# A change to a kernel

A Trainium2 kernel in raw Bass. Each change is traced through the code before it is run; then its result is given, and at the end why.

## The inputs

The reference program's inputs, by name, type and shape:

~~~text
L0_attn_hidden_states: float32 [2, 512, 256]
L0_attn_w_qkv: float32 [768, 256]
L0_attn_w_o: float32 [256, 256]
L0_ffn_wq: float32 [256, 2048]
L0_ffn_bq: float32 [2048]
L0_ffn_wk: float32 [256, 2048]
L0_ffn_bk: float32 [2048]
L0_ffn_wv: float32 [256, 2048]
L0_ffn_bv: float32 [2048]
L0_ffn_wo: float32 [2048, 256]
L0_ffn_bo: float32 [256]
L0_ffn_ln1_w: float32 [256]
L0_ffn_ln1_b: float32 [256]
L0_ffn_ln2_w: float32 [256]
L0_ffn_ln2_b: float32 [256]
L0_ffn_w_gate: float32 [256, 4]
L0_ffn_we1: float32 [4, 256, 256]
L0_ffn_be1: float32 [4, 256]
L0_ffn_we2: float32 [4, 256, 256]
L0_ffn_be2: float32 [4, 256]
L1_attn_norm_w: float32 [256]
L1_attn_in_proj_w: float32 [1024, 256]
L1_attn_conv_w: float32 [512, 1, 4]
L1_attn_conv_b: float32 [512]
L1_attn_x_proj_w: float32 [33, 512]
L1_attn_dt_w: float32 [512, 1]
L1_attn_dt_b: float32 [512]
L1_attn_A_log: float32 [512, 16]
L1_attn_D_param: float32 [512]
L1_attn_out_proj_w: float32 [256, 512]
L1_ffn_Wr: float32 [256, 8]
L1_ffn_Wg: float32 [8, 256, 256]
L1_ffn_Wu: float32 [8, 256, 256]
L1_ffn_Wd: float32 [8, 256, 256]
~~~

## The kernel

This version passes the check below. Parts that the changes do not touch are left out, as marked.

~~~python
from contextlib import ExitStack
import concourse.bass as bass
from concourse import mybir
ALU = mybir.AluOpType
ACT = mybir.ActivationFunctionType
AX = mybir.AxisListType
F32 = mybir.dt.float32
F32R = mybir.dt.float32r
BF16 = mybir.dt.bfloat16
U32 = mybir.dt.uint32
ds = bass.ds
P = 128
D = 256
KD = D // P
T = 1024
NT = T // P
B = 2
S = T // B
QT = S // P
EPS = 1e-5
A_H, A_HD = 16, 16
A_G = 4
A_GROUPS = A_H // A_G
A_STEPS = B * A_G * QT
B_H, B_HD = 16, 128
# ... lines 26 to 29 left out
DI = 512
KI = DI // P
NS = 16
TAPS = 4
class Order:
    def __init__(self, eng, sem, base=0):
        self.eng, self.sem, self.base, self.n = eng, sem, base, 0
    def mark(self, ins):
        ins.then_inc(self.sem, 1)
        self.n += 1
    def sync(self, behind=0):
        self.eng.wait_ge(self.sem, self.base + (self.n - behind))
def build_program(nc, a, out):
    top = ExitStack()
    with top:
        def sb(name, shape, dt=F32, ctx=top):
            return ctx.enter_context(nc.sbuf_tensor(name, shape, dt))
        sems = {}
        def sem(name):
            if name not in sems:
                sems[name] = top.enter_context(nc.semaphore(name))
            return sems[name]
        psum = top.enter_context(nc.psum_tensor("psum", [P, 8, 512], F32))
        bank = [psum[:, i, :] for i in range(8)]
        ident = sb("ident", [P, P])
# ... lines 55 to 58 left out
        res = sb("res", [P, NT, D])
        pre = sb("pre", [P, NT, D])
        nrm = sb("nrm", [P, NT, D])
        xT = sb("xT", [P, KD, T])
        xh, xl = sb("xh", [P, KD, T], F32R), sb("xl", [P, KD, T], F32R)
# ... lines 64 to 71 left out
        rmsw = sb("rmsw", [P, KD])
# ... lines 73 to 88 left out
        def norm_stats(v, own, t, src):
            own.mark(v.bn_stats(stats[:, t, :], src[:, t, :]))
            own.sync()
            own.mark(v.bn_aggr(mv[:, t, :], stats[:, t, :]))
        def norm_apply(v, own, k, src, dst, ready=None):
# ... lines 94 to 106 left out
        def transpose_tokens(pe, src, src_ready, done, kt_n=KD, base=0):
# ... lines 108 to 114 left out
        def evac_transposed(eng, which, done, ready, scale=None, bias=None):
            for half in range(2):
                eng.wait_ge(done, half * KD + which + 1)
                src = bank[half * KD + which][:, :]
                dst = xT[:, which, half * S:(half + 1) * S]
                w = scale[:, which:which + 1] if scale is not None else 1.0
                b = bias[:, which:which + 1] if bias is not None else 0.0
                if which == 0:
                    ins = eng.activation(dst, src, ACT.Identity, bias=b, scale=w)
                elif scale is None:
                    ins = eng.tensor_copy(dst, src)
                else:
                    ins = eng.tensor_scalar(dst, src, w, b, ALU.mult, ALU.add)
                ins.then_inc(ready, 1)
        lay = ExitStack()
        with lay:
# ... lines 131 to 144 left out
            HALF = A_STEPS // B
# ... lines 146 to 149 left out
            with nc.Block() as blk:
# ... lines 151 to 156 left out
                                         a["xT"][kt * P:(kt + 1) * P, half * S:(half + 1) * S]).then_inc(sem(f"a_x{half}"), 16)
# ... lines 158 to 169 left out
                def _(pe):
# ... lines 171 to 214 left out
                    def weigh(g, e):
                        b, i = e // QT, e % QT
                        wait_taken(g, A_G * e + A_G - 2)
                        wait_taken(g, A_G * e + A_G - 1)
# ... lines 219 to 225 stand in the diff
                                                val[b][:, j, 32 * h:32 * h + 32],
# ... lines 227 to 276 left out
                    with pe.Fori(0, A_GROUPS - 1) as g:
# ... lines 278 to 287 stand in the diff
                            ins = pe.matmul(bank[t % 4][:, 0:D], attT[:, g, t * P:(t + 1) * P], wo[:, g, :],
                                            start=(g == 0), stop=(g == A_GROUPS - 1))
# ... lines 290 to 293 left out
                def _(act):
# ... lines 295 to 298 left out
                    def group(g, last):
                        for s in range(A_STEPS + 2):
                            if s < A_STEPS:
# ... lines 302 to 305 left out
                                act.activation(pr[s % 3][:, 0:w], sc[s % 3][:, 0:w], ACT.Exp, bias=nmax[:, s:s + 1],
                                               scale=1.0, accum_out=ssum[:, s:s + 1]).then_inc(sem("a_exp"), 1)
                            if s == A_STEPS and not last:
                                take(qT[0][:, :], g * 5 + 5, q_scale)
                            if s >= 2 and on_act(s - 2):
                                w = (step(s - 2)[1] + 1) * P
                                act.wait_ge(sem("a_turned"), g * A_STEPS + (s - 1))
                                act.activation(prT[(s - 2) % (2 * A_G)][:, 0:w], tp[s % 2][:, 0:w],
                                               ACT.Copy).then_inc(sem("a_prT_act"), 1)
                            if s == HALF + 4:
                                take(rT[:, :], g * 5 + 4)
                            if s == A_STEPS and not last:
# ... lines 318 to 324 stand in the diff
                    take(qT[1][:, :], 3, q_scale)
                    with act.Fori(0, A_GROUPS - 1) as g:
# ... lines 327 to 329 left out
                    evac_transposed(act, 0, sem("a_turn2"), sem("a_xT"), ln1w, ln1b)
                @blk.vector
                def _(v):
# ... lines 333 to 342 left out
                    def widen(g, b):
                        cols = slice(b * HALF, (b + 1) * HALF)
# ... lines 345 to 353 left out
                                        rT[:, :], ALU.mult).then_inc(sem("a_out"), 1)
                    def group(g, last):
# ... lines 356 to 373 left out
                        if not last:
                            take_keys(1, g * 3 + 5)
# ... lines 376 to 381 stand in the diff
                    take(val[1][:, :, :].rearrange("p t d -> p (t d)"), 3)
                    with v.Fori(0, A_GROUPS - 1) as g:
# ... lines 384 to 406 left out
        lay = ExitStack()
        with lay:
# ... lines 409 to 426 left out
            with nc.Block() as blk:
# ... lines 428 to 445 left out
                def _(pe):
# ... lines 447 to 476 left out
                    def turn(h, s):
# ... lines 478 to 480 left out
                        for j in range(s % QT + 1):
                            ins = pe.transpose(tp[s % 2][:, j * P:(j + 1) * P], pr[s % 3][:, j * P:(j + 1) * P],
                                               ident[:, :])
                        ins.then_inc(sem("b_turned"), 1)
# ... lines 485 to 491 stand in the diff
                        ins.then_inc(sem("b_weighed"), 1)
                    def head(h, last):
# ... lines 494 to 511 left out
                    with pe.Fori(0, B_H - 1) as h:
# ... lines 513 to 519 stand in the diff
                        for h in range(B_H):
                            ins = pe.matmul(bank[t % 4][:, 0:D], attT[:, h, t * P:(t + 1) * P], wo[:, h, :],
# ... lines 522 to 526 left out
                def _(act):
# ... lines 528 to 531 left out
                                       ACT.Identity, bias=bv[:, ds(h, 1)]).then_inc(sem("b_out"), 1)
                    def head(h, last):
# ... lines 534 to 537 left out
                        for s in range(B_STEPS + 2):
                            if s < B_STEPS:
# ... lines 540 to 543 left out
                                act.activation(pr[s % 3][:, 0:w], sc[s % 3][:, 0:w], ACT.Exp, bias=nmax[:, s:s + 1],
                                               scale=1.0, accum_out=ssum[:, s:s + 1]).then_inc(sem("b_exp"), 1)
                            if s >= 2:
                                b, i = (s - 2) // QT, (s - 2) % QT
                                act.wait_ge(sem("b_turned"), h * B_STEPS + (s - 1))
                                act.activation(prT[b][:, 0:i + 1, i * P:(i + 1) * P],
                                               tp[s % 2][:, 0:(i + 1) * P].rearrange("p (j q) -> p j q", q=P),
                                               ACT.Copy).then_inc(sem("b_prT"), 1)
# ... lines 552 to 557 stand in the diff
                    evac_transposed(act, 0, sem("b_turn2"), sem("b_xT"), ln2w, ln2b)
                @blk.vector
                def _(v):
                    own = Order(v, sem("v_own_b"))
                    half = P // 2
# ... lines 563 to 623 left out
        def mixture(tag, experts, gated, init, k_norm):
# ... lines 625 to 628 left out
            with lay:
# ... lines 630 to 637 left out
                acc = sb(name + "acc", [P, NT, D], ctx=lay)
# ... lines 639 to 647 left out
                with nc.Block() as blk:
                    @blk.sync
                    def _(sp):
                        sp.dma_start(wr[:, :, :], a[name + "wr"].rearrange("(k p) e -> p k e", p=P)).then_inc(sem(name + "wr"), 16)
# ... lines 652 to 657 stand in the diff
                                sp.wait_ge(sem(name + "w_lo"), i * 4 + (k - 3))
# ... lines 659 to 683 left out
                                    pe.wait_ge(sem(name + "acc"), t - 3)
                                pe.matmul(down[t % 4][:, 0:D], combT[:, t * P:(t + 1) * P], b2[:, :],
                                          start=True, stop=True).then_inc(sem(name + "bias"), 1)
# ... lines 687 to 713 left out
                                    pe.wait_ge(sem(name + "acc"), i * (2 * NT) + (NT * (k + 1) + t - 3))
# ... lines 715 to 725 left out
                    def _(act):
# ... lines 727 to 743 left out
                        def pair(i, first=False, last=False):
                            for k in range(2):
# ... lines 746 to 755 left out
                                else:
                                    for mt in range(KF):
# ... lines 758 to 760 left out
                                        act.activation(hid[mt][:, :],
                                                       psum[:, 2 * mt:2 * mt + 2, :].rearrange("p b s -> p (b s)"), ACT.Gelu,
                                                       bias=b1[:, mt, ds(i * 2 + k, 1)]).then_inc(sem(name + "hid"), 1)
# ... lines 764 to 778 left out
                        pair(0, first=True, last=(pairs == 1))
                        if pairs > 2:
# ... lines 781 to 786 stand in the diff
                        pe8 = probs8[:, :, 0:experts]
                        def wide(x, n=experts):
# ... lines 789 to 849 left out
                        def split(i, n, src):
# ... lines 851 to 855 left out
                            v.tensor_tensor(hid_l[k][:, mt, c * S:(c + 1) * S], src, hi.bitcast(F32),
                                            ALU.subtract).then_inc(sem(name + "hid_lo"), 1)
                        route_shift()
                        for c in range(B):
                            half = slice(c * S, (c + 1) * S)
# ... lines 861 to 867 stand in the diff
                                    split(i, n, hid[n % 2][:, 0:S])
                                    if first and n == 0:
                                        route_softmax()
                                    if first and n == 1:
                                        route_top()
                                    if first and n == 2:
                                        route_weights()
                                    if first and n == 3:
                                        init(v, own, acc, down, sem(name + "bias"), sem(name + "acc"))
                            else:
                                if first:
                                    route_softmax()
                                    route_top()
                                for n in range(8):
                                    split(i, n, hid[n // 2 % 2][:, n % 2 * S:(n % 2 + 1) * S])
                                    if first and n == 5:
                                        route_weights()
                                if first:
                                    init(v, own, acc, down, sem(name + "bias"), sem(name + "acc"))
                            for k in range(2):
                                for t in range(NT):
                                    v.wait_ge(sem(name + "down"), i * (2 * NT) + (NT * k + t + 1))
                                    v.wait_ge(sem(name + "acc"), i * (2 * NT) + (NT * k + t + 1))
# ... lines 891 to 902 stand in the diff
                        def split_up(i, k):
                            pool.wait_ge(sem(name + "w_hi"), i * 4 + (1 + k))
                            pool.tensor_tensor(wup_l[k][:, :, :, :], up_in[k][:, 0:n_up, :, :],
                                               wup_h[k][:, :, :, :].bitcast(F32),
                                               ALU.subtract).then_inc(sem(name + "w_lo"), 1)
# ... lines 908 to 912 left out
                        def pair(i, last=False):
                            for k in range(2):
                                split_down(i, k)
                            if not last:
                                for k in range(2):
                                    split_up(i + 1, k)
# ... lines 919 to 924 left out
                        if k_norm == 7:
                            dst = out.rearrange("b s d -> (b s) d").rearrange("(t p) d -> p t d", p=P)
                            for half in range(2):
                                pool.wait_ge(sem(name + "normed"), 4 * (half + 1))
                                pool.dma_start(dst[:, 4 * half:4 * half + 4, :],
                                               res[:, 4 * half:4 * half + 4, :]).then_inc(sem("stored"), 16)
                            pool.wait_ge(sem("stored"), 32)
        def init_b(v, own, acc, down, bias, ready):
            for t in range(NT):
                own.mark(v.tensor_tensor(acc[:, t, :], res[:, t, :], pre[:, t, :], ALU.add))
            for t in range(NT):
# ... lines 936 to 953 stand in the diff
            dt = xin
            du = sb("c_du", [P, KI, T], ctx=lay)
            conv = [sb(f"c_conv{i}", [P, B, S], ctx=lay) for i in range(2)]
            bc_f = sb("c_bc_f", [2 * NS, T], ctx=lay)
# ... lines 958 to 1009 stand in the diff
                                  start=True, stop=True).then_inc(sem("c_bb"), 1)
                        pe.matmul(cb[u][:, :], sel[:, ds(n + NS, 1), :].rearrange("p a m -> p (a m)"), cols_b,
                                  start=True, stop=True).then_inc(sem("c_cb"), 1)
                    def total(b, n, stop=False):
                        for m in range(KI):
                            pe.wait_ge(sem("c_hc"), n * KI + (b * NS * KI + KI + m + 1))
                            pe.matmul(yacc[m][:, :], ident[:, :], hc[m][:, :], start=False,
                                      stop=stop).then_inc(sem("c_sum"), 1)
                    def two(b, j, last):
                        for u in range(2):
                            total(b, j * 2 + u, last and u == 1)
# ... lines 1021 to 1030 stand in the diff
                        spread(b, 0, 0)
# ... lines 1032 to 1034 left out
                                      stop=False).then_inc(sem("c_sum"), 1)
# ... lines 1036 to 1042 stand in the diff
                            pe.wait_ge(sem("c_pre"), t - 3)
# ... lines 1044 to 1047 left out
                    pe.wait_ge(sem("c_pre"), NT)
# ... lines 1049 to 1079 stand in the diff
                    def two(b, j, last):
                        for u in range(2):
                            for m in range(KI):
                                act.wait_ge(sem("c_scan"), j * (2 * KI) + (b * NS * KI + KI * u + m + 1))
                                act.wait_ge(sem("c_nega"), 1)
# ... lines 1085 to 1096 stand in the diff
                        two(b, NS // 2 - 1, True)
                    evac_transposed(act, 0, sem("c_turn2"), sem("c_xT2"))
# ... lines 1099 to 1119 stand in the diff
                        own.mark(v.tensor_scalar(conv[m % 2][:, :, :], xin[:, m, :, 0:S], cw[:, m, 0:1], cols[:, CB, m:m + 1],
                                                 ALU.mult, ALU.add))
                        for k in range(1, TAPS):
                            own.sync()
                            ins = v.scalar_tensor_tensor(out=conv[m % 2][:, :, :], in0=xin[:, m, :, k:k + S],
                                                         scalar=cw[:, m, k:k + 1], in1=conv[m % 2][:, :, :],
                                                         op0=ALU.mult, op1=ALU.add)
                            if k < TAPS - 1:
# ... lines 1128 to 1174 stand in the diff
                    def times_c(b, n, m, u):
                        done = b * NS * KI + m + 1
                        v.wait_ge(sem("c_scan"), n * KI + (KI + done))
                        if m == 0:
                            v.wait_ge(sem("c_cb"), n + (b * NS + 1))
                        v.wait_ge(sem("c_sum"), n * KI + (b * (NS + 1) * KI + m + 1))
                        v.tensor_tensor(hc[m][:, :], st[m][:, :], cb[u][:, :], ALU.mult).then_inc(sem("c_hc"), 1)
# ... lines 1182 to 1189 left out
                    for b in range(B):
                        with v.Fori(0, NS // 2) as j:
# ... lines 1192 to 1197 stand in the diff
                        v.wait_ge(sem("c_oproj"), t + 1)
                        v.scalar_tensor_tensor(out=pre[:, t, :], in0=res[:, t, :], scalar=2.0,
                                               in1=bank[t % 4][:, 0:D], op0=ALU.mult,
                                               op1=ALU.add).then_inc(sem("c_pre"), 1)
                        v.wait_ge(sem("c_pre"), t + 1)
                        norm_stats(v, own, t, pre)
                    norm_apply(v, own, 6, pre, res, sem("c_res"))
# ... lines 1205 to 1219 stand in the diff
                    pool_rstd(pool, 6)
        def init_d(v, own, acc, down, bias, ready):
            for t in range(NT):
                v.tensor_copy(acc[:, t, :], res[:, t, :]).then_inc(ready, 1)
        mixture("d", MOE_D, True, init_d, 7)
def kernel(**inputs):
# ... lines 1226 to 1235 left out
    def put(name, v):
        arrays["in_" + name] = np.ascontiguousarray(v)
# ... lines 1238 to 1246 left out
    sel = np.zeros((P, 2 * NS, P), f32)
# ... lines 1248 to 1277 left out
    put("m_b1", x["L0_ffn_be1"].reshape(MOE_B, KF, P).transpose(2, 1, 0))
# ... lines 1279 to 1286 stand in the diff
                            by_part(x["L1_attn_dt_b"]), by_part(x["L1_attn_D_param"])], 1))
# ... lines 1288 to 1298 left out
~~~

## The check

Each version is built for the chip and then run in the instruction-level simulator with its race detector on. The run must end, and the outputs must be finite and agree with the reference within bounds. A version can fail by a data race, a semaphore race, a deadlock, NaN or inf, wrong values, a read of memory that it has not written, or a refusal by the build. The simulator fills memory that was never written with NaN and refuses most reads of bytes that still belong to an earlier tile.

## Change 1, to the kernel above

~~~diff
--- before.py
+++ after.py
@@ -219,7 +219,7 @@
                         if i == 0:
                             pe.wait_ge(sem("a_x0_out"), g * 5 + 2)
                             pe.wait_ge(sem("a_x1_out"), g * 3 + 3)
-                            pe.wait_ge(sem("a_out"), g * 2 + b)
+                            pe.wait_ge(sem("a_out"), g * 2 + (b + 1))
                         for j in range(i + 1):
                             for h in range(A_G):
                                 ins = pe.matmul(ob[32 * h:32 * h + 32, i * P:(i + 1) * P],
@@ -278,10 +278,10 @@
                         group(g, False)
                     group(A_GROUPS - 1, True)
                     pe.wait_ge(sem("a_wo"), 16)
-                    pe.wait_ge(sem("a_out"), 2 * A_GROUPS - 1)
+                    pe.wait_ge(sem("a_out"), 2 * A_GROUPS)
                     for t in range(NT):
                         if t == QT:
-                            pe.wait_ge(sem("a_out"), 2 * A_GROUPS)
+                            pe.wait_ge(sem("a_out"), 2 * A_GROUPS + 1)
                         if t >= 4:
                             pe.wait_ge(sem("a_pre"), t - 3)
                         for g in range(A_GROUPS):
@@ -318,7 +318,7 @@
                                 take(val[0][:, :, :].rearrange("p t d -> p (t d)"), g * 5 + 6)
                         if not last:
                             take(qT[1][:, :], g * 5 + 7, q_scale)
-                        act.wait_ge(sem("a_out"), g * 2 + 1)
+                        act.wait_ge(sem("a_out"), g * 2 + 2)
                         take(rT[:, :], g * 5 + (5 if last else 8))
                     take(qT[0][:, :], 1, q_scale)
                     take(val[0][:, :, :].rearrange("p t d -> p (t d)"), 2)
@@ -376,6 +376,7 @@
                             take(val[1][:, :, :].rearrange("p t d -> p (t d)"), g * 3 + 6)
                         results(g, 1, g * 5 + (5 if last else 8))
                     v.memset(power[:, :], -0.5).then_inc(sem("power"), 1)
+                    v.sem_inc(sem("a_out"), 1)
                     v.wait_ge(sem("a_zeroed"), 2)
                     take_keys(0, 1)
                     take_keys(1, 2)
@@ -485,7 +486,7 @@
                     def weigh(h, b):
                         pe.wait_ge(sem("b_prT"), h * B_STEPS + QT * (b + 1))
                         pe.wait_ge(sem("b_val"), h * 2 + (b + 1))
-                        pe.wait_ge(sem("b_out"), h * 2 + b)
+                        pe.wait_ge(sem("b_out"), h * 2 + (b + 1))
                         for j in range(QT):
                             ins = pe.matmul(ob[:, j * P:S], val[:, b * QT + j, :], prT[b][:, j, j * P:S],
                                             start=(j == 0), stop=(j == QT - 1))
@@ -513,7 +514,7 @@
                         head(h, False)
                     head(B_H - 1, True)
                     pe.wait_ge(sem("b_wo"), 16)
-                    pe.wait_ge(sem("b_out"), 2 * B_H)
+                    pe.wait_ge(sem("b_out"), 2 * B_H + 1)
                     for t in range(NT):
                         if t >= 4:
                             pe.wait_ge(sem("b_h"), t - 3)
@@ -552,6 +553,7 @@
                             if s == QT + 3:
                                 out_head(h, 0)
                         out_head(h, 1)
+                    act.sem_inc(sem("b_out"), 1)
                     with act.Fori(0, B_H - 1) as h:
                         head(h, False)
                     head(B_H - 1, True)
@@ -652,6 +654,8 @@
                         if not gated:
                             sp.dma_start(b1[:, :, :], a[name + "b1"]).then_inc(sem(name + "b1"), 16)
                             sp.dma_start(b2[:, :], a[name + "b2"]).then_inc(sem(name + "b2"), 16)
+                        if tag == "m":
+                            load_state_space(sp)
                         with sp.Fori(1, pairs) as i:
                             for k in range(2):
                                 src = a[name + "wup"][ds(i * 2 + k, 1), :, :, :, :].rearrange("a p c k n -> p (a c k) n")
@@ -781,6 +785,11 @@
                             with act.Fori(1, pairs - 1) as i:
                                 pair(i)
                         pair(pairs - 1, last=True)
+                        if tag == "m":
+                            for t in range(NT):
+                                act.wait_ge(sem(name + "normed"), t + 1)
+                                act.activation(pre[:, t, :], res[:, t, :], ACT.Square,
+                                               accum_out=ssq[:, t:t + 1]).then_inc(sem("c_ssq"), 1)
                     @blk.vector
                     def _(v):
                         own = Order(v, sem("v_own_" + tag))
@@ -861,7 +870,7 @@
                             v.wait_ge(sem("x_hi_" + tag), c + 1)
                             v.tensor_tensor(xl[:, :, half], xT[:, :, half], xh[:, :, half].bitcast(F32),
                                             ALU.subtract).then_inc(sem("x_lo_" + tag), 1)
-                        def pair(i, first=False):
+                        def pair(i, first=False, last=False):
                             if gated:
                                 for n in range(8):
                                     product(i, n)
@@ -891,12 +900,14 @@
                                     v.scalar_tensor_tensor(out=acc[:, t, :], in0=down[t % 4][:, 0:D],
                                                            scalar=comb[:, t, ds(i * 2 + k, 1)], in1=acc[:, t, :],
                                                            op0=ALU.mult, op1=ALU.add).then_inc(sem(name + "acc"), 1)
+                                    if last and k == 1:
+                                        v.wait_ge(sem(name + "acc"), i * (2 * NT) + (NT * (k + 1) + t + 1))
+                                        norm_stats(v, own, t, acc)
                         pair(0, True)
-                        with v.Fori(1, pairs) as i:
-                            pair(i)
-                        v.wait_ge(sem(name + "acc"), NT * (experts + 1))
-                        for t in range(NT):
-                            norm_stats(v, own, t, acc)
+                        if pairs > 2:
+                            with v.Fori(1, pairs - 1) as i:
+                                pair(i)
+                        pair(pairs - 1, last=True)
                         norm_apply(v, own, k_norm, acc, res, sem(name + "normed"))
                     @blk.gpsimd
                     def _(pool):
@@ -936,18 +947,29 @@
                 own.sync()
                 v.wait_ge(bias, t + 1)
                 v.tensor_tensor(acc[:, t, :], down[t % 4][:, 0:D], acc[:, t, :], ALU.add).then_inc(ready, 1)
+        ssq = sb("ssq", [P, NT])
+        ahead = top.enter_context(ExitStack())
+        win = sb("c_win", [P, KD, 2 * DI], ctx=ahead)
+        wx = sb("c_wx", [P, KI, 2 * NS + 1], ctx=ahead)
+        wout = sb("c_wout", [P, KI, D], ctx=ahead)
+        cw = sb("c_cw", [P, KI, TAPS], ctx=ahead)
+        cols = sb("c_cols", [P, 4, KI], ctx=ahead)
+        alog = sb("c_alog", [P, KI, NS], ctx=ahead)
+        sel = sb("c_sel", [P, 2 * NS, P], BF16, ctx=ahead)
+        sel_step = sb("c_sel_step", [P, P], ctx=ahead)
+        def load_state_space(sp):
+            sp.dma_start(win[:, :, :], a["c_win"].rearrange("(k p) n -> p k n", p=P)).then_inc(sem("c_loaded"), 16)
+            sp.dma_start(cw[:, :, :], a["c_cw"]).then_inc(sem("c_loaded"), 16)
+            sp.dma_start(cols[:, :, :], a["c_cols"]).then_inc(sem("c_loaded"), 16)
+            sp.dma_start(alog[:, :, :], a["c_alog"]).then_inc(sem("c_loaded"), 16)
+            sp.dma_start(wx[:, :, :], a["c_wx"].rearrange("(k p) n -> p k n", p=P)).then_inc(sem("c_loaded"), 16)
+            sp.dma_start(sel_step[:, :], a["c_sel_step"]).then_inc(sem("c_loaded"), 16)
+            sp.dma_start(sel[:, :, :], a["c_sel"]).then_inc(sem("c_loaded"), 16)
+            sp.dma_start(wout[:, :, :], a["c_wout"].rearrange("(k p) n -> p k n", p=P)).then_inc(sem("c_loaded"), 16)
         mixture("m", MOE_B, False, init_b, 4)
         lay = ExitStack()
         with lay:
-            win = sb("c_win", [P, KD, 2 * DI], ctx=lay)
-            wx = sb("c_wx", [P, KI, 2 * NS], ctx=lay)
-            wdt = sb("c_wdt", [P, KI, P], ctx=lay)
-            wout = sb("c_wout", [P, KI, D], ctx=lay)
-            cw = sb("c_cw", [P, KI, TAPS], ctx=lay)
-            cols = sb("c_cols", [P, 4, KI], ctx=lay)
-            alog = sb("c_alog", [P, KI, NS], ctx=lay)
             nega = sb("c_nega", [P, KI, NS], ctx=lay)
-            sel = sb("c_sel", [P, 2 * NS, P], BF16, ctx=lay)
             xin = sb("c_xin", [P, KI, B, S + TAPS - 1], ctx=lay)
             gz = sb("c_gz", [P, KI, T], ctx=lay)
             xc = sb("c_xc", [P, KI, T], ctx=lay)
@@ -958,52 +980,84 @@
             bc_p = sb("c_bc_p", [2 * NS, T], BF16, ctx=lay)
             bcs = sb("c_bcs", [P, T], BF16, ctx=lay)
             dg = sb("c_dg", [P, KI, P], ctx=lay)
+            dtap = sb("c_dtap", [P, TAPS, P], ctx=lay)
             bs = [sb(f"c_bs{u}", [P, S], ctx=lay) for u in range(2)]
             da = [sb(f"c_da{m}", [P, S], ctx=lay) for m in range(KI)]
             dbu = [sb(f"c_dbu{m}", [P, S], ctx=lay) for m in range(KI)]
+            with ExitStack() as early:
+                win_h = sb("c_win_h", [P, KD, 2 * DI], F32R, ctx=early)
+                win_l = sb("c_win_l", [P, KD, 2 * DI], F32R, ctx=early)
             st = [sb(f"c_st{m}", [P, S], ctx=lay) for m in range(KI)]
             hc = [sb(f"c_hc{m}", [P, S], ctx=lay) for m in range(KI)]
-            ssq = sb("c_ssq", [P, NT], ctx=lay)
             yacc, bb, cb = bank[0:4], bank[4:6], bank[6:8]
+            bconv, bproj, bstep = bank[0:2], bank[2:4], bank[4:6]
+            bz = [bank[i] for i in (6, 7, 0, 1)]
+            row = 2 * NS
+            CH = [(b, m) for b in range(B) for m in range(KI)]
+            def halved(b):
+                return slice(b * S, (b + 1) * S)
+            def split_rows(eng, own, b):
+                rest = bc_f[:, halved(b)]
+                part = bc_p[:, halved(b)]
+                own.mark(eng.tensor_copy(bcs[0:32, halved(b)], bs[b][0:32, :]))
+                own.sync()
+                own.mark(eng.tensor_tensor(rest, bs[b][0:32, :], bcs[0:32, halved(b)], ALU.subtract))
+                own.sync()
+                own.mark(eng.tensor_copy(part, rest))
+                own.sync()
+                own.mark(eng.tensor_tensor(rest, rest, part, ALU.subtract))
+                own.mark(eng.tensor_copy(bcs[32:64, halved(b)], part))
+                own.sync()
+                eng.tensor_copy(bcs[64:96, halved(b)], rest).then_inc(sem("c_split"), 1)
             CB, DTW, DTB, DP = range(4)
             def by_b(x):
                 return x.rearrange("p (b s) -> p b s", b=B)
             with nc.Block() as blk:
                 @blk.sync
                 def _(sp):
-                    sp.dma_start(win[:, :, :], a["c_win"].rearrange("(k p) n -> p k n", p=P)).then_inc(sem("c_win"), 16)
-                    sp.dma_start(cw[:, :, :], a["c_cw"]).then_inc(sem("c_small"), 16)
-                    sp.dma_start(cols[:, :, :], a["c_cols"]).then_inc(sem("c_small"), 16)
-                    sp.dma_start(alog[:, :, :], a["c_alog"]).then_inc(sem("c_small"), 16)
-                    sp.dma_start(wx[:, :, :], a["c_wx"].rearrange("(k p) n -> p k n", p=P)).then_inc(sem("c_wx"), 16)
-                    sp.dma_start(wdt[:, :, :], a["c_wdt"].rearrange("(k p) n -> p k n", p=P)).then_inc(sem("c_wx"), 16)
-                    sp.dma_start(sel[:, :, :], a["c_sel"]).then_inc(sem("c_sel"), 16)
-                    sp.dma_start(wout[:, :, :], a["c_wout"].rearrange("(k p) n -> p k n", p=P)).then_inc(sem("c_wout"), 16)
                     load_first("d", sp, True)
                 @blk.tensor
                 def _(pe):
                     transpose_tokens(pe, nrm, sem("c_nrm"), sem("c_turn"), base=0)
-                    pe.wait_ge(sem("c_win"), 16)
-                    pe.wait_ge(sem("c_xT"), 4)
-                    for n in range(16):
+                    def in_proj(n, dst):
                         m, b = n // 2, n % 2
+                        for kt in range(KD):
+                            wh, wl = (w[:, kt, m * P:(m + 1) * P] for w in (win_h, win_l))
+                            x_h, x_l = (x[:, kt, b * S:(b + 1) * S] for x in (xh, xl))
+                            pe.matmul(dst[:, :], wh, x_h, start=(kt == 0), stop=False)
+                            pe.matmul(dst[:, :], wl, x_h, start=False, stop=False)
+                            ins = pe.matmul(dst[:, :], wh, x_l, start=False, stop=(kt == KD - 1))
+                        ins.then_inc(sem("c_in"), 1)
+                    pe.wait_ge(sem("c_win_lo"), 1)
+                    for n in range(8):
+                        if n < 2:
+                            pe.wait_ge(sem("c_x_lo"), 2 * n + 2)
                         if n >= 4:
                             pe.wait_ge(sem("c_in_out"), n - 3)
-                        for kt in range(KD):
-                            ins = pe.matmul(bank[4 + n % 4][:, :], win[:, kt, m * P:(m + 1) * P],
-                                            xT[:, kt, b * S:(b + 1) * S], start=(kt == 0), stop=(kt == KD - 1))
-                        ins.then_inc(sem("c_in"), 1)
-                    pe.wait_ge(sem("c_wx"), 32)
-                    pe.wait_ge(sem("c_xc"), KI)
+                        in_proj(n, bank[4 + n % 4])
+                    pe.wait_ge(sem("c_dtap"), TAPS)
+                    pe.wait_ge(sem("c_zero"), 2)
+                    for b in range(B):
+                        pe.wait_ge(sem("c_in_out"), 7 + b)
+                        for k in range(TAPS):
+                            ins = pe.matmul(bconv[b][:, :], dtap[:, k, :], xin[:, KI - 1, b, k:k + S],
+                                            start=(k == 0), stop=(k == TAPS - 1))
+                        ins.then_inc(sem("c_conv_pe"), 1)
+                    pe.wait_ge(sem("c_loaded"), 128)
+                    pe.wait_ge(sem("c_xc"), KI + 1)
                     for b in range(B):
                         for kt in range(KI):
-                            ins = pe.matmul(bank[b][0:2 * NS, :], wx[:, kt, :], xc[:, kt, b * S:(b + 1) * S],
+                            ins = pe.matmul(bproj[b][0:row + 1, :], wx[:, kt, :], xc[:, kt, b * S:(b + 1) * S],
                                             start=(kt == 0), stop=(kt == KI - 1))
                         ins.then_inc(sem("c_bc"), 1)
-                        for kt in range(KI):
-                            ins = pe.matmul(bank[2 + b][:, :], wdt[:, kt, :], xc[:, kt, b * S:(b + 1) * S],
-                                            start=(kt == 0), stop=(kt == KI - 1))
-                        ins.then_inc(sem("c_step"), 1)
+                    for b in range(B):
+                        pe.wait_ge(sem("c_rows"), b + 1)
+                        pe.matmul(bstep[b][:, :], sel_step[:, :], bs[b][:, :], start=True,
+                                  stop=True).then_inc(sem("c_step"), 1)
+                    for n in range(8):
+                        if n >= 4:
+                            pe.wait_ge(sem("c_z"), n - 3)
+                        in_proj(8 + n, bz[n % 4])
                     def spread(b, n, u):
                         cols_b = bcs[:, b * S:(b + 1) * S]
                         pe.matmul(bb[u][:, :], sel[:, ds(n, 1), :].rearrange("p a m -> p (a m)"), cols_b,
@@ -1021,10 +1075,11 @@
                             if not last:
                                 pe.wait_ge(sem("c_bs"), j * 2 + (b * NS + u + 1))
                                 spread(b, j * 2 + (u + 2), u)
-                    pe.wait_ge(sem("c_split"), 1)
-                    pe.wait_ge(sem("c_sel"), 16)
+                    pe.wait_ge(sem("c_split"), 2)
+                    pe.wait_ge(sem("c_loaded"), 128)
                     pe.wait_ge(sem("c_hc"), KI)
                     pe.wait_ge(sem("c_v"), 2 * KI)
+                    pe.wait_ge(sem("c_z"), 8)
                     for b in range(B):
                         if b:
                             pe.wait_ge(sem("c_y"), KI)
@@ -1036,7 +1091,7 @@
                         with pe.Fori(0, NS // 2 - 1) as j:
                             two(b, j, False)
                         two(b, NS // 2 - 1, True)
-                    pe.wait_ge(sem("c_wout"), 16)
+                    pe.wait_ge(sem("c_loaded"), 128)
                     pe.wait_ge(sem("c_y"), 2 * KI)
                     for t in range(NT):
                         if t >= 4:
@@ -1049,31 +1104,50 @@
                     transpose_tokens(pe, res, sem("c_res"), sem("c_turn2"))
                 @blk.scalar
                 def _(act):
-                    for t in range(NT):
-                        act.activation(pre[:, t, :], res[:, t, :], ACT.Square,
-                                       accum_out=ssq[:, t:t + 1]).then_inc(sem("c_ssq"), 1)
-                    evac_transposed(act, 0, sem("c_turn"), sem("c_xT"), rmsw, None)
-                    for n in range(16):
-                        m, b = n // 2, n % 2
+                    act.wait_ge(sem("c_loaded"), 128)
+                    act.activation(win_h[:, :, :], win[:, :, :], ACT.Copy).then_inc(sem("c_win_hi"), 1)
+                    for half in range(2):
+                        act.wait_ge(sem("c_turn"), half * KD + 1)
+                        cols_x = slice(half * S, (half + 1) * S)
+                        act.activation(xT[:, 0, cols_x], bank[half * KD][:, :], ACT.Identity,
+                                       scale=rmsw[:, 0:1]).then_inc(sem("c_x0"), 1)
+                        act.wait_ge(sem("c_x0"), half + 1)
+                        act.activation(xh[:, 0, cols_x], xT[:, 0, cols_x], ACT.Copy).then_inc(sem("c_x0_hi"), 1)
+                    for n in range(8):
                         act.wait_ge(sem("c_in"), n + 1)
-                        if m < KI:
-                            act.activation(xin[:, m, b, TAPS - 1:], bank[4 + n % 4][:, :],
-                                           ACT.Copy).then_inc(sem("c_in_out"), 1)
-                        else:
-                            act.activation(gz[:, m - KI, b * S:(b + 1) * S], bank[4 + n % 4][:, :],
-                                           ACT.Silu).then_inc(sem("c_in_out"), 1)
-                    for m in range(KI):
+                        act.activation(xin[:, n // 2, n % 2, TAPS - 1:], bank[4 + n % 4][:, :],
+                                       ACT.Copy).then_inc(sem("c_in_out"), 1)
+                    def silu_conv(m):
                         act.wait_ge(sem("c_conv"), m + 1)
                         act.activation(xc[:, m, :], conv[m % 2][:, :, :].rearrange("p b s -> p (b s)"),
                                        ACT.Silu).then_inc(sem("c_xc"), 1)
-                    act.wait_ge(sem("c_small"), 48)
+                    silu_conv(0)
+                    silu_conv(1)
+                    act.wait_ge(sem("c_loaded"), 128)
+                    for b in range(B):
+                        act.wait_ge(sem("c_conv_pe"), b + 1)
+                        act.activation(xc[:, KI - 1, b * S:(b + 1) * S], bconv[b][:, :], ACT.Silu,
+                                       bias=cols[:, CB, KI - 1:KI]).then_inc(sem("c_xc"), 1)
+                    silu_conv(2)
+                    for b in range(B):
+                        act.wait_ge(sem("c_bc"), b + 1)
+                        act.wait_ge(sem("c_zero"), 5)
+                        act.activation(bs[b][0:row + 1, :], bproj[b][0:row + 1, :], ACT.Copy).then_inc(sem("c_rows"), 1)
                     act.activation(nega[:, :, :], alog[:, :, :], ACT.Exp).then_inc(sem("c_ea"), 1)
+                    for n, (b, m) in enumerate(CH):
+                        act.wait_ge(sem("c_v"), n + 1)
+                        act.activation(du[:, m, b * S:(b + 1) * S], dt[:, m, b, 0:S], ACT.Abs).then_inc(sem("c_abs"), 1)
+                    for n, (b, m) in enumerate(CH):
+                        x = du[:, m, b * S:(b + 1) * S]
+                        act.wait_ge(sem("c_abs"), n + 1)
+                        act.activation(x, x, ACT.Exp, scale=-1.0).then_inc(sem("c_e"), 1)
+                    for n, (b, m) in enumerate(CH):
+                        x = du[:, m, b * S:(b + 1) * S]
+                        act.wait_ge(sem("c_e"), n + 1)
+                        act.activation(x, x, ACT.Ln, bias=1.0).then_inc(sem("c_l"), 1)
                     for m in range(KI):
-                        act.wait_ge(sem("c_nabs"), m + 1)
-                        act.activation(du[:, m, :], du[:, m, :], ACT.Exp).then_inc(sem("c_e"), 1)
-                    for m in range(KI):
-                        act.wait_ge(sem("c_e"), m + 1)
-                        act.activation(du[:, m, :], du[:, m, :], ACT.Ln, bias=1.0).then_inc(sem("c_l"), 1)
+                        act.wait_ge(sem("c_z"), 2 * m + 2)
+                        act.activation(gz[:, m, :], gz[:, m, :], ACT.Silu).then_inc(sem("c_gz"), 1)
                     def copy_b(b, n, u):
                         act.wait_ge(sem("c_bb"), n + (b * NS + 1))
                         act.activation(bs[u][:, :], bb[u][:, :], ACT.Copy).then_inc(sem("c_bs"), 1)
@@ -1085,12 +1159,13 @@
                                 act.activation(da[m][:, :], dt[:, m, b, 0:S], ACT.Exp,
                                                scale=nega[:, m, ds(j * 2 + u, 1)]).then_inc(sem("c_da"), 1)
                             if not (last and u == 1):
-                                act.wait_ge(sem("c_dbu"), j * (2 * KI) + (b * NS * KI + KI * u))
+                                act.wait_ge(sem("c_dbu"), j * (2 * KI) + (b * NS * KI + KI * (u + 1)))
                                 copy_b(b, j * 2 + (u + 1), (u + 1) % 2)
-                    act.wait_ge(sem("c_dt"), KI)
+                    act.wait_ge(sem("c_split"), 2)
                     for b in range(B):
+                        act.wait_ge(sem("c_dt"), (b + 1) * KI)
                         if b:
-                            act.wait_ge(sem("c_dbu"), NS * KI)
+                            act.wait_ge(sem("c_dbu"), NS * KI + KI)
                         copy_b(b, 0, 0)
                         with act.Fori(0, NS // 2 - 1) as j:
                             two(b, j, False)
@@ -1099,21 +1174,35 @@
                 @blk.vector
                 def _(v):
                     own = Order(v, sem("v_own_c"))
-                    own.mark(v.memset(xin[:, :, :, 0:TAPS - 1], 0.0))
-                    own.mark(v.memset(bcs[:, :].bitcast(F32), 0.0))
                     v.wait_ge(sem("c_ssq"), NT)
                     v.tensor_scalar(var_eps[:, :], ssq[:, :], 1.0 / D, EPS, ALU.mult,
                                     ALU.add).then_inc(sem("var_ready"), 1)
+                    v.wait_ge(sem("c_loaded"), 128)
+                    for k in range(TAPS):
+                        v.tensor_scalar(dtap[:, k, :], ident[:, :], cw[:, KI - 1, k:k + 1], None,
+                                        ALU.mult).then_inc(sem("c_dtap"), 1)
+                    for m in range(KI):
+                        v.tensor_scalar(dg[:, m, :], ident[:, :], cols[:, DP, m:m + 1], None,
+                                        ALU.mult).then_inc(sem("c_hc"), 1)
                     v.wait_ge(sem("rstd_ready"), 5)
                     for t in range(NT):
                         v.tensor_scalar(nrm[:, t, :], res[:, t, :], rstd[:, t:t + 1], None,
                                         ALU.mult).then_inc(sem("c_nrm"), 1)
                     for half in range(2):
+                        cols_x = slice(half * S, (half + 1) * S)
                         v.wait_ge(sem("c_turn"), half * KD + 2)
-                        v.tensor_scalar(xT[:, 1, half * S:(half + 1) * S], bank[half * KD + 1][:, :],
-                                        rmsw[:, 1:2], None, ALU.mult).then_inc(sem("c_xT"), 1)
-                    v.wait_ge(sem("c_small"), 48)
-                    for m in range(KI):
+                        own.mark(v.tensor_scalar(xT[:, 1, cols_x], bank[half * KD + 1][:, :],
+                                                 rmsw[:, 1:2], None, ALU.mult))
+                        own.sync()
+                        own.mark(v.tensor_copy(xh[:, 1, cols_x], xT[:, 1, cols_x]))
+                        own.sync()
+                        for kt in (1, 0):
+                            if kt == 0:
+                                v.wait_ge(sem("c_x0_hi"), half + 1)
+                            v.tensor_tensor(xl[:, kt, cols_x], xT[:, kt, cols_x], xh[:, kt, cols_x].bitcast(F32),
+                                            ALU.subtract).then_inc(sem("c_x_lo"), 1)
+                    v.wait_ge(sem("c_zero"), 2)
+                    for m in range(KI - 1):
                         v.wait_ge(sem("c_in_out"), 2 * m + 2)
                         if m >= 2:
                             v.wait_ge(sem("c_xc"), m - 1)
@@ -1128,47 +1217,36 @@
                                 own.mark(ins)
                             else:
                                 ins.then_inc(sem("c_conv"), 1)
-                    for m in range(KI):
-                        v.tensor_scalar(dg[:, m, :], ident[:, :], cols[:, DP, m:m + 1], None,
-                                        ALU.mult).then_inc(sem("c_hc"), 1)
+                    v.wait_ge(sem("c_zero"), 5)
+                    v.wait_ge(sem("c_rows"), 1)
+                    split_rows(v, own, 0)
+                    for n, (b, m) in enumerate(CH):
+                        v.wait_ge(sem("c_step"), b + 1)
+                        v.tensor_scalar(dt[:, m, b, 0:S], bstep[b][:, :], cols[:, DTW, m:m + 1],
+                                        cols[:, DTB, m:m + 1], ALU.mult, ALU.add).then_inc(sem("c_v"), 1)
+                    for n in range(8):
+                        v.wait_ge(sem("c_in"), 8 + n + 1)
+                        v.tensor_copy(gz[:, n // 2, n % 2 * S:(n % 2 + 1) * S], bz[n % 4][:, :]).then_inc(sem("c_z"), 1)
                     v.wait_ge(sem("c_ea"), 1)
                     v.tensor_scalar(nega[:, :, :], nega[:, :, :], -1.0, None, ALU.mult).then_inc(sem("c_nega"), 1)
-                    for b in range(B):
-                        half = slice(b * S, (b + 1) * S)
-                        v.wait_ge(sem("c_bc"), b + 1)
-                        own.mark(v.tensor_copy(bcs[0:32, half], bank[b][0:32, :]))
-                        own.sync()
-                        own.mark(v.tensor_tensor(bc_f[:, half], bank[b][0:32, :], bcs[0:32, half], ALU.subtract))
-                        own.sync()
-                        own.mark(v.tensor_copy(bc_p[:, half], bc_f[:, half]))
-                        own.sync()
-                        own.mark(v.tensor_tensor(bc_f[:, half], bc_f[:, half], bc_p[:, half], ALU.subtract))
-                        own.mark(v.tensor_copy(bcs[32:64, half], bc_p[:, half]))
-                        own.sync()
-                        own.mark(v.tensor_copy(bcs[64:96, half], bc_f[:, half]))
-                    own.sync()
-                    v.sem_inc(sem("c_split"), 1)
+                    def softplus(b, m):
+                        v.wait_ge(sem("c_l"), b * KI + m + 1)
+                        return v.scalar_tensor_tensor(out=dt[:, m, b, 0:S], in0=dt[:, m, b, 0:S], scalar=0.0,
+                                                      in1=du[:, m, halved(b)], op0=ALU.max, op1=ALU.add)
+                    def times_u(eng, b, m):
+                        eng.wait_ge(sem("c_dt"), b * KI + m + 1)
+                        return eng.tensor_tensor(du[:, m, halved(b)], dt[:, m, b, 0:S], xc[:, m, halved(b)], ALU.mult)
+                    for m in (0, 1, 2, 3):
+                        softplus(0, m).then_inc(sem("c_dt"), 1)
+                    for m in (0, 1):
+                        times_u(v, 0, m).then_inc(sem("c_du"), 1)
                     for m in range(KI):
-                        for b in range(B):
-                            v.wait_ge(sem("c_step"), b + 1)
-                            v.tensor_scalar(dt[:, m, b, 0:S], bank[2 + b][:, :], cols[:, DTW, m:m + 1],
-                                            cols[:, DTB, m:m + 1], ALU.mult, ALU.add).then_inc(sem("c_v"), 1)
-                    for m in range(KI):
-                        v.wait_ge(sem("c_v"), 2 * (m + 1))
-                        v.scalar_tensor_tensor(out=by_b(du[:, m, :]), in0=dt[:, m, :, 0:S], scalar=-1.0,
-                                               in1=dt[:, m, :, 0:S],
-                                               op0=ALU.mult, op1=ALU.min).then_inc(sem("c_nabs"), 1)
-                    for m in range(KI):
-                        v.wait_ge(sem("c_l"), m + 1)
-                        v.scalar_tensor_tensor(out=dt[:, m, :, 0:S], in0=dt[:, m, :, 0:S], scalar=0.0,
-                                               in1=by_b(du[:, m, :]),
-                                               op0=ALU.max, op1=ALU.add).then_inc(sem("c_dt"), 1)
-                        v.wait_ge(sem("c_dt"), m + 1)
-                        v.tensor_tensor(by_b(du[:, m, :]), dt[:, m, :, 0:S], by_b(xc[:, m, :]), ALU.mult).then_inc(sem("c_scan"), 1)
+                        softplus(1, m).then_inc(sem("c_dt"), 1)
+                        times_u(v, 1, m).then_inc(sem("c_scan"), 1)
                     def scan(b, n, m):
                         done = b * NS * KI + m + 1
                         v.wait_ge(sem("c_da"), n * KI + done)
-                        v.wait_ge(sem("c_dbu"), n * KI + done)
+                        v.wait_ge(sem("c_dbu"), n * KI + (KI + done))
                         v.wait_ge(sem("c_hc"), n * KI + done)
                         v.tensor_tensor_scan(st[m][:, :], da[m][:, :], dbu[m][:, :], 0.0, ALU.mult,
                                              ALU.add).then_inc(sem("c_scan"), 1)
@@ -1192,6 +1270,7 @@
                             two(b, j)
                         for m in range(KI):
                             v.wait_ge(sem("c_sum"), (NS + 1) * KI * (b + 1) - KI + m + 1)
+                            v.wait_ge(sem("c_gz"), m + 1)
                             z = gz[:, m, b * S:(b + 1) * S]
                             v.tensor_tensor(z, yacc[m][:, :], z, ALU.mult).then_inc(sem("c_y"), 1)
                     for t in range(NT):
@@ -1205,15 +1284,34 @@
                     evac_transposed(v, 1, sem("c_turn2"), sem("c_xT2"))
                 @blk.gpsimd
                 def _(pool):
+                    own = Order(pool, sem("pool_own_c"))
+                    for b in range(B):
+                        pool.memset(xin[:, :, b, 0:TAPS - 1], 0.0).then_inc(sem("c_zero"), 1)
                     pool_rstd(pool, 5)
+                    pool.wait_ge(sem("c_win_hi"), 1)
+                    pool.tensor_tensor(win_l[:, :, :], win[:, :, :], win_h[:, :, :].bitcast(F32), ALU.subtract).then_inc(sem("c_win_lo"), 1)
+                    pool.memset(bcs[:, :].bitcast(F32), 0.0).then_inc(sem("c_zero"), 1)
+                    for b in range(B):
+                        ins = pool.memset(bs[b][:, :], 0.0)
+                        ins.then_inc(sem("c_zero"), 1)
                     def inputs(b, n, u):
                         pool.wait_ge(sem("c_bs"), n + (b * NS + 1))
                         for m in range(KI):
                             pool.wait_ge(sem("c_scan"), n * KI + (b * NS * KI + m + 1))
                             pool.tensor_tensor(dbu[m][:, :], du[:, m, b * S:(b + 1) * S], bs[u][:, :],
                                                ALU.mult).then_inc(sem("c_dbu"), 1)
-                    pool.wait_ge(sem("c_scan"), KI)
+                    pool.wait_ge(sem("c_rows"), 2)
+                    split_rows(pool, own, 1)
+                    pool.wait_ge(sem("c_split"), 2)
+                    for m in (2, 3):
+                        pool.wait_ge(sem("c_dt"), m + 1)
+                        own.mark(pool.tensor_tensor(du[:, m, halved(0)], dt[:, m, 0, 0:S], xc[:, m, halved(0)], ALU.mult))
+                    own.sync()
+                    pool.sem_inc(sem("c_dbu"), KI)
+                    pool.wait_ge(sem("c_du"), 2)
                     for b in range(B):
+                        if b:
+                            pool.wait_ge(sem("c_scan"), KI)
                         with pool.Fori(0, NS // 2) as j:
                             for u in range(2):
                                 inputs(b, j * 2 + u, u)
@@ -1279,8 +1377,8 @@
     put("m_b2", x["L0_ffn_be2"])
     put("rmsw", by_part(x["L1_attn_norm_w"]))
     put("c_win", x["L1_attn_in_proj_w"].T)
-    put("c_wx", x["L1_attn_x_proj_w"][0:2 * NS].T)
-    put("c_wdt", np.broadcast_to(x["L1_attn_x_proj_w"][2 * NS][:, None], (DI, P)))
+    put("c_wx", x["L1_attn_x_proj_w"].T)
+    put("c_sel_step", np.repeat((np.arange(P) == 2 * NS).astype(f32)[:, None], P, 1))
     put("c_wout", x["L1_attn_out_proj_w"].T)
     put("c_cw", x["L1_attn_conv_w"].reshape(KI, P, TAPS).transpose(1, 0, 2))
     put("c_cols", np.stack([by_part(x["L1_attn_conv_b"]), by_part(x["L1_attn_dt_w"].reshape(-1)),
~~~

### Trace

1. Hunks in order.
- Attention A: waits on `a_out` in PE and ACT go up by one; VectorE gains `v.sem_inc(sem("a_out"), 1)`.
- Attention B: waits on `b_out` go up by one; ACT gains `act.sem_inc(sem("b_out"), 1)`.
- Mixture: sync calls `load_state_space` for "m"; ACT writes `pre` and `ssq`; VectorE peels the last pair and moves `norm_stats` into it.
- Between blocks: `ssq` and the `ahead` tiles are allocated on `top`, with eight DMAs on `c_loaded`.
- State space: `dtap`; `win_h`/`win_l` under `st`/`hc`; new bank names; split input projection; PE convolution for channel block 3; a 33-row projection; the step through `sel_step`; softplus per (b, m); work moved to GpSimd; `c_dbu` shifted by KI.
- Host: `c_wx` gets all rows, `c_sel_step` replaces `c_wdt`.

2. `a_out`. With g=0, b=0 the wait is 1, met by the `sem_inc` that VectorE issues before its loop; b=1 needs 2, one result more. At g=3, b=1 it is 8, after seven results. The tail waits are 8 and 9, formerly 7 and 8, and ACT's `g * 2 + 2` was `g * 2 + 1`. Could the added increment stand in for a result? Every printed wait moved by the same one, and the increment is issued ahead of all results.

3. `b_out`. Waits become h*2+1 and h*2+2, final 33; the ACT increment precedes its head loop. Printed results come from ACT's `out_head`, later in its stream. The counts agree.

4. Peeled pair. After (i, k, t), `acc` has NT from init plus i*16 + 8k + t + 1, which is `i * (2 * NT) + (NT * (k + 1) + t + 1)`. For t=0, k=1 of the last pair the statistics wait for exactly the write just issued. Does a single-pair mixture run pair 0 twice? ACT's printed code also ends with an unguarded `pair(pairs - 1, last=True)`, so at least two pairs exist. `own` marks occur only outside the loop, so its static count stays right.

5. `ssq` in block m. ACT waits `normed` t+1, then reads `res[:, t]` and overwrites `pre[:, t]`. `init_b` read `pre` on VectorE and passed `own.sync()` before `normed` could rise. VectorE later waits `c_ssq` NT. Closed.

6. Loads. Eight DMAs of 16 give 128, and every wait asks 128, so no partial count is trusted, as the Trainium skill's DMA page demands. The `ahead` tiles take 8192+528+4096+64+64+256+8192+512 = 21904 bytes and now live through both mixtures. The mixture totals are left out, so no limit can be formed. In the state-space block those bytes were mostly present before; `dtap` and `sel_step` roughly replace `wdt`, a growth near 0.5 KiB.

7. `early`: 16384 bytes of `win_h`/`win_l` are reused by `st` and `hc`, also 16384. When is the last read of `win_h`? In `in_proj(15)`. VectorE waits `c_in` up to 16 for the `gz` copies before any scan writes `st` or any `times_c` writes `hc`. PE matmuls complete in order, so the increment on the last covers the earlier ones. No overlap.

8. Input projection. ACT writes `win_h`, GpSimd waits `c_win_hi` and writes `win_l`, PE waits `c_win_lo`. For n=0 PE waits `c_x_lo` 2 (kt 1 and 0 of half 0), for n=1 it waits 4. VectorE makes `xl` kt 0 after `c_x0_hi`. All four operands are F32R. Banks 4 to 7 are guarded from n=4 by `c_in_out` n-3; n=7 waits 4, bank 7's previous reader.

9. Convolution on PE. `dtap[:, k]` is the identity times the tap column, so four accumulated matmuls reproduce the taps. b=0 waits `c_in_out` 7 (n=6 is m=3, b=0), b=1 waits 8; padding zeros are covered by `c_zero` 2. Could `c_zero` 2 come from another memset? GpSimd issues both `xin` memsets first, and the third follows `pool_rstd` and a wait. Banks 0 and 1 held transposes; `c_x_lo` 4 proves both halves evacuated. `c_xc` totals 2+2+1 = 5 = KI+1, and VectorE's m=2 wait of 1 frees `conv[0]`.

10. Projection. `wx` has 33 columns; ACT copies rows 0 to 32 into `bs[b]` after `c_zero` 5 (2+1+2 memsets), so rows 33 to 127 are zeros, not NaN. `sel_step` has ones on row 32, so `bstep` broadcasts the step row. Banks 2, 3 were transposes; banks 4, 5 were drained by `c_in_out` 8.

11. Row splits. VectorE does b=0, GpSimd b=1, on disjoint columns. Two-input operations start in quadrant 0. On GpSimd the skill warns that consecutive instructions do not order the cores; the cross-partition copies of `part` and `rest` stand behind `own.sync()` of their producers. `bcs` is zeroed earlier, and `c_rows` 2 follows `c_zero` 5. GpSimd's copy from partitions 0-31 to 32-63: the Trainium skill does not say that start partitions must match, and it touches no PSUM. `c_split` reaches 2 only with both.

12. `bs` reuse. ACT's first `copy_b` writes `bs[0]` after `c_split` 2; PE's step read is covered because ACT has waited `c_v` 8, which follows `c_step`. 

13. z half. `bz` uses banks 6, 7, 0, 1: the first two drained by `c_in_out` 8, the last two by `c_xc` 5. n=4 waits `c_z` 1, n=7 waits 4. ACT's Silu waits `2 * m + 2`; the final product waits `c_gz`. `spread` and `yacc` follow `c_z` 8 and `c_v` 8.

14. Does writing `dt`, which is `xin`, hit convolution readers? The `c_step` wait follows `c_xc` 5, hence VectorE's and PE's reads. Softplus: Abs, Exp with scale -1, Ln with bias 1, then max(x, 0) plus that; all indices are b*KI+m. The `c_dt` order is (0,0..3) then (1,0..3), matching every wait.

15. `c_dbu`. GpSimd adds KI after its own `du` products for m=2, 3 and `own.sync()`. Scan n=0, m=0 needs 5, the first real product. ACT's u=0, j=0 asks 4; u=1 asks 8, after n=0 has read `bs[0]`; j=3, u=0 asks 28, which is n=5 finished. b=1 starts at 68 = KI plus 64. `du` m=0, 1 come through `c_du` 2, and b=1 through `c_scan` KI.

16. Cycles? GpSimd n=0 waits `c_scan` m+1, supplied by `times_u(v, 1, m)`, which needs ACT's Ln only. ACT's Ln needs `c_v`; VectorE's `c_ea` wait needs an Exp that ACT issues before Abs; PE's z matmuls need only VectorE's copies. No cycle appears.

17. The riskiest access is `st`/`hc` over `win_h`/`win_l`, closed by `v.wait_ge(sem("c_in"), 8 + n + 1)`. The remaining doubt is the unformed mixture space total and GpSimd's shifted copies. No fault was found, so the forecast is a pass.

Verdict before the run: it passes the check (chance of passing: 79 in 100).

### Result

The version passed the check.

## Why change 1 passed

A near version failed with a data race:

~~~text
RaceCondition: Single-core race (core 0)
READ(m_acc) without proper synchronization with prior op WRITE(m_acc) which is DVE instruction #1063, but this READ is only synchronized with DVE instructions through #1059.
Prior Instruction I-3531 : DVE TensorScalarPtr wait:S[m_acc]>=25 out=[dt.float32@m_acc_set:[[2048, 128], [1, 256]]] in=[dt.float32@psum_set+2048:[[4096, 128], [1, 256]], dt.float32@comb_set+3:[[64, 128], [1, 1]], dt.float32@m_acc_set:[[2048, 128], [1, 256]]] op0=AluOpType.mult reverse0=False op1=AluOpType.add reverse1=False apply_transpose=False is_tensor_scalar_addr=False is_scalar_tensor_tensor=True is_tensor_tensor_scan=False negate_second_output=False  update:S[m_acc]++1
[cut]
~~~

From that version to this one:

~~~diff
--- before.py
+++ after.py
@@ -902,5 +902,5 @@
                                                            op0=ALU.mult, op1=ALU.add).then_inc(sem(name + "acc"), 1)
                                     if last and k == 1:
-                                        v.wait_ge(sem(name + "acc"), i * (2 * NT) + (NT * k + t + 2))
+                                        v.wait_ge(sem(name + "acc"), i * (2 * NT) + (NT * (k + 1) + t + 1))
                                         norm_stats(v, own, t, acc)
                         pair(0, True)
~~~

The likeliest break was the moved `norm_stats(v, own, t, acc)`, which reads `acc[:, t, :]` on VectorE right after VectorE writes it. The line that holds it is `v.wait_ge(sem(name + "acc"), i * (2 * NT) + (NT * (k + 1) + t + 1))`. Init gives 8 increments, so at i=1, k=1, t=0 the write just issued is number 8 + 16 + 8 + 1 = 33, and the wait asks 16 + 16 + 0 + 1 = 33.

The near version asked `i * (2 * NT) + (NT * k + t + 2)`, which is 26 there, seven short. Its message names that write: `wait:S[m_acc]>=25` and `comb_set+3` give i=1, k=1, t=0, DVE #1063. The reader was ordered only through #1059. Four back fits PE's wait `i * (2 * NT) + (NT * (k + 1) + t - 3)`, 29, reached through `down`; this route is likely, as the lines around it are left out. The reader is not printed; likely it is the first `bn_stats`.

The deciding rule comes from a skill page and the message agrees: the VectorE page says DRAIN does not make a same-engine read-after-write safe. In the earlier kernel one wait for `NT * (experts + 1)` stood before all the statistics. The near version on a chip: not run.

The trace in hindsight. The forecast was right. Step 4 decided it: it counted NT from init plus `i*16 + 8k + t + 1` and matched that to the new wait, 33 at i=1, t=0. Step 17 ranks `st`/`hc` over `win_h` as riskiest; the near version's run points to step 4's wait instead. Step 6 rests on left-out lines: the mixture totals are not printed, and no printed line closes `ahead`. The result settles that the space fits and that the build accepts GpSimd's copies to partitions 32-63 and 64-95; how the chip treats those copies is not run.

To carry over. When a read is moved into the loop that produces its data on the same VectorE queue, recount the semaphore including increments from initialisation, and check that the wait reaches the count of the very write whose data it reads, here the one just issued.
